# Adapter-conditioned linear layer, then shared and top-two routed experts

A Trainium2 kernel in raw Bass, and a series of changes to it. Each change is traced through the code, then its result is given.

The kernel handles 4096 tokens as 16 chunks of 256: a conditioning product with masked low-rank adapters, a residual with two shared experts, and 16 routed experts over sorted tokens. Operands are split into high and low fp16 halves by the scalar and vector engines, and the tensor engine combines them in passes into eight PSUM banks. The sync engine streams chunks through reused SBUF places such as `xres`, `arena` and `rows`, while GpSimd does partition maxima, gathers and constants. The first six chunks' shared sums go to `s_dram` and come back later; the other ten are finished in `late`. Each engine has its own program, ordered against the others by counting semaphores.

## The inputs

The reference program's inputs, by name, type and shape:

~~~text
x: float32 [64, 64, 512]
itok_B_0_6: int32 [64]
L0_cond_W: float32 [512, 512]
L0_cond_A: float32 [8, 16, 512]
L0_cond_Bm: float32 [8, 512, 16]
L0_cond_scalings: float32 [8]
L0_ffn_Wsh_up: float32 [2, 512, 256]
L0_ffn_Wsh_down: float32 [2, 256, 512]
L0_ffn_Wrt_up: float32 [16, 512, 256]
L0_ffn_Wrt_down: float32 [16, 256, 512]
L0_ffn_W_router: float32 [512, 16]
~~~

## The kernel

This version passes the check below. Parts that the changes do not touch are left out, as marked.

~~~python
from contextlib import ExitStack
import concourse.bass as bass
from concourse import mybir
F32 = mybir.dt.float32
BF16 = mybir.dt.bfloat16
F16 = mybir.dt.float16
I32 = mybir.dt.int32
U32 = mybir.dt.uint32
ALU = mybir.AluOpType
ACT = mybir.ActivationFunctionType
AX_X = mybir.AxisListType.X
RMAX = bass.bass_isa.ReduceOp.max
P = 128
B, S, H = 64, 64, 512
TOK = B * S
HK = H // P
D = 256
DM = D // P
E_SH, E_RT = 2, 16
K_TOP = 2
N_AD, RANK = 8, 16
AR = N_AD * RANK
assert AR == P
CHUNK = 256
NT = CHUNK // P
NB = CHUNK // S
NC = TOK // CHUNK
TT = TOK // P
EM = E_SH * DM
EARLY = 6
LATE = NC - EARLY
AHEAD = range(EARLY + 2, EARLY + 6)
NJ = (TOK * K_TOP + E_RT * (P - 1)) // P
NJ_2 = NJ // 2
NJ_ALL = NJ + 1
assert NJ % 2 == 1
GRP = 8
NG = TT // GRP * K_TOP
WU, WD = HK * D, DM * H
UP_HI, UP_LO, DN_HI, DN_LO = 0, WU, 2 * WU, 2 * WU + WD
WE = 2 * (WU + WD)
SPLITS = 2 * (E_RT + 1)
A_HALF = NC // 2
SCALED = LIN_W, LIN_A, SH_UP, SH_DN, RT_UP, RT_DN, C_EARLY, C_ALL = range(8)
SH_FIRST, SH_REST, ROUTED = range(3)
EXP_ONE = 1 << 23
TOP = 14
BIAS = 127
HEAD = 2 * (TOP + 1) + H.bit_length() - 1 - (TOP + 1)
assert EARLY == NC - EARLY - 4 and EARLY <= A_HALF and NC % 4 == 0 and NC == E_RT and EM == HK and NG == 8
def adaln_moe_kernel(nc, xT, x_rows, idx, WT, AT, BmT, scal, sh_up, sh_dn, rt_w, w_r, out):
    ctx = ExitStack()
    with ctx:
        def sb(name, shape, dt=F32):
            return ctx.enter_context(nc.sbuf_tensor(name, shape, dt))
        def sem(name):
            return ctx.enter_context(nc.semaphore(name))
        def sems(name, n=2):
            return [sem(f"{name}{s}") for s in range(n)]
        xc_dram = nc.dram_tensor("xc_dram", [TOK, H], F32, kind="Internal").ap()
        xcT_dram = nc.dram_tensor("xcT_dram", [NC, P, HK * CHUNK], F32, kind="Internal").ap()
        s_dram = nc.dram_tensor("s_dram", [TOK, H], F32, kind="Internal").ap()
        r_dram = nc.dram_tensor("r_dram", [NJ * P, H], F32, kind="Internal").ap()
        shw = sb("shw", [P, E_SH, WE], F16)
        rtw = sb("rtw", [P, E_RT + 1, WE], F16)
        def arrived(e):
            return rtw[:, bass.ds(e, 1), :].rearrange("p a n -> p (a n)").bitcast(F32)
        w_place, a_place = 13, 14
        w_in = arrived(w_place).rearrange("p (k h) -> p k h", k=HK)
        at_in = arrived(a_place)[:, 0:HK * AR].rearrange("p (k r) -> p k r", k=HK)
        spare = rtw[:, E_RT, :].bitcast(F32)
        condT_in = spare[:, 0:HK * CHUNK]
        xres = spare[:, HK * CHUNK:].rearrange("p (t h) -> p t h", t=NT)
        act_in = [sb(f"act_in{s}", [P, HK, CHUNK]) for s in range(2)]
        rows = [sb(f"rows{s}", [P, NT, H]) for s in range(2)]
        hid = [sb(f"hid{s}", [P, HK, CHUNK]) for s in range(2)]
        xam = [sb(f"xam{s}", [P, CHUNK]) for s in range(2)]
        actT = [v[:].rearrange("p k t -> p (k t)").bitcast(F16).rearrange("p (a k t) -> p a k t", a=2, k=HK) for v in act_in]
        hidT = [v[:].rearrange("p k t -> p (k t)").bitcast(F16).rearrange("p (a k t) -> p a k t", a=2, k=EM) for v in hid]
        arena = sb("arena", [P, HK * CHUNK])
        tmp = sb("tmp", [P, EM * CHUNK])
        mid = [tmp[:, s * D:(s + 1) * D] for s in range(2)]
        xp = [v[:].bitcast(F16).rearrange("p (a k t) -> p a k t", a=2, k=HK) for v in (tmp, arena)]
        midT = [tmp[:, (2 + s) * D:(3 + s) * D].bitcast(F16).rearrange("p (a m t) -> p a m t", a=2, m=DM) for s in range(2)]
        region = sb("region", [P, HK * H + HK * AR + H + HK * E_RT])
        def carve(sizes):
            at, views = 0, []
            for shape, dt in sizes:
                n = 1
                for d in shape:
                    n *= d
                words = n * (4 if dt is F32 else 2) // 4
                v = region[:, at:at + words]
                at += words
                if dt is not F32:
                    v = v.bitcast(dt)
# ... lines 97 to 110 left out
        late = rtw[:].rearrange("p e n -> p (e n)").bitcast(F32)
        assert (NC + 4 * K_TOP) * NT * H + (2 * HK + EM) * CHUNK <= E_RT * WE // 2
        def sum_rows(c, n=1):
            return late[:, bass.ds(c * NT * H, n * NT * H)].rearrange("p (t h) -> p t h", h=H)
        def routed_row(slot, r, t):
            at = ((NC + slot * K_TOP + r) * NT + t) * H
            return late[:, at:at + H]
        ident = sb("ident", [P, P])
        lower = sb("lower", [P, P], BF16)
        ones = sb("ones", [P, P], BF16)
        iota_p = xam[1][:].bitcast(F16).rearrange("p (l n) -> p l n", n=GRP // 2)
        iota_e = sb("iota_e", [P, E_RT])
# ... lines 123 to 139 left out
        words = TT * E_RT // 2
        oh = [arena[:, r * words:(r + 1) * words].bitcast(BF16).rearrange("p (t e) -> p t e", t=TT) for r in range(K_TOP + 1)]
        oh_sum = oh.pop()
        at = (K_TOP + 1) * words
        hi_i, lo_i = [arena[:, at + n * K_TOP * TT:at + (n + 1) * K_TOP * TT].bitcast(I32)
                      .rearrange("p (r t) -> p r t", r=K_TOP) for n in range(2)]
        at += 2 * K_TOP * TT
        hi_f, lo_f = [arena[:, at + n * K_TOP * TT // 2:at + (n + 1) * K_TOP * TT // 2].bitcast(F16)
                      .rearrange("p (r t) -> p r t", r=K_TOP) for n in range(2)]
        cnt_i = sb("cnt_i", [P, E_RT], I32)
# ... lines 150 to 165 left out
        scale = sb("scale", [P, len(SCALED)], I32)
        unscale = sb("unscale", [P, len(SCALED)], I32)
        un_up, to_mid, un_dn = sb("un_up", [P, 3]), sb("to_mid", [P, 3]), sb("un_dn", [P, 3])
        x_max = [sb(f"x_max{s}", [P, 1]) for s in range(2)]
        x_max_all = [sb(f"x_max_all{s}", [P, 1]) for s in range(2)]
        x_expo = [sb(f"x_expo{s}", [P, 1], I32) for s in range(2)]
        x_unscale = [sb(f"x_unscale{s}", [P, 1], I32) for s in range(2)]
        x_scale = [sb(f"x_scale{s}", [P, 1], I32) for s in range(2)]
        un_cond = [sb(f"un_cond{s}", [P, 1]) for s in range(2)]
        w_to_a = sb("w_to_a", [P, 1])
        def col(v, n):
            return v[:, n:n + 1]
        slot_idx = [sb(f"slot_idx{s}", [P, 1], I32) for s in range(2)]
        bank = [ctx.enter_context(nc.psum_tensor(f"bank{i}", [P, 512], F32)) for i in range(8)]
        XA, COND, XPOSE, LOGIT = bank[0], bank[1:3] + bank[6:8], bank[3:5], bank[5]
        PRE, TOT, INV, TILE_E = bank[6], bank[7], bank[0], bank[5]
        UP, DOWN = bank[1:3], bank[3:5]
        R_XT, R_UP, R_MT, R_DN = [bank[0], bank[5]], bank[6:8], bank[2:0:-1], bank[3:5]
        w_adapters, w_mask, w_cond, w_shared = sem("w_adapters"), sem("w_mask"), sem("w_cond"), sem("w_shared")
        w_loaded = sems("w_loaded", E_RT)
        lot_max_ready, lot_sum_ready, largest_ready, reduced, scale_ready, un_ready = (
            sem("lot_max_ready"), sem("lot_sum_ready"), sem("largest_ready"), sem("reduced"), sem("scale_ready"), sem("un_ready"))
        w_half, w_split, c_chunk_ready = sem("w_half"), sem("w_split"), sem("c_chunk_ready")
        ahead_loaded = sem("ahead_loaded")
        condT_loaded, condT_half, actT_ready = sems("condT_loaded"), sem("condT_half"), sem("actT_ready")
        hid_half, hid_ready = sem("hid_half"), sem("hid_ready")
        xgT_half, midT_half = sem("xgT_half"), sem("midT_half")
        iotas, masks, consts = sem("iotas"), sem("masks"), sem("consts")
        sort_iotas, val_found = sem("sort_iotas"), sem("val_found")
        v_step = sem("v_step")
        lin_half, lin_split = sem("lin_half"), sem("lin_split")
        x_max_found, x_max_ready, x_reduced = sem("x_max_found"), sem("x_max_ready"), sem("x_reduced")
        x_expo_ready, x_scale_ready = sem("x_expo_ready"), sem("x_scale_ready")
        x_half, x_split = sem("x_half"), sem("x_split")
        act_loaded, act_used = sems("act_loaded"), sem("act_used")
        xa_ready, xam_ready = sem("xa_ready"), sem("xam_ready")
        cond_ready, rows_ready = sem("cond_ready"), sem("rows_ready")
        xpose_ready, condT_ready = sem("xpose_ready"), sem("condT_ready")
        rows_stored, condT_stored = sems("rows_stored"), sems("condT_stored")
        logit_ready, logit_copied, best_ready = sem("logit_ready"), sem("logit_copied"), sem("best_ready")
        place_found, top_ready = sem("place_found"), sem("top_ready")
        onehot_ready, prefix_ready = sem("onehot_ready"), sem("prefix_ready")
        shifted_ready, exp_ready = sem("shifted_ready"), sem("exp_ready")
        tile_col_ready, tile_row_ready = sem("tile_col_ready"), sem("tile_row_ready")
        place_ready, place_used, sorted_ready = sem("place_ready"), sem("place_used"), sem("sorted_ready")
        up_ready, gelu_ready = sem("up_ready"), sem("gelu_ready")
        down_ready, shared_ready = sem("down_ready"), sem("shared_ready")
        x_loaded = sem("x_loaded")
        idx_first, idx_ready = sem("idx_first"), sem("idx_ready")
        xg_loaded = sems("xg_loaded")
        xgT_psum, xgT_ready = sem("xgT_psum"), sem("xgT_ready")
        r_up_ready, r_gelu_ready = sem("r_up_ready"), sem("r_gelu_ready")
        midT_psum, midT_ready = sem("midT_psum"), sem("midT_ready")
        r_dn_ready, rrow_ready = sem("r_dn_ready"), sem("rrow_ready")
        rrow_stored = sems("rrow_stored")
        y_loaded, e_loaded, c_r_loaded = sems("y_loaded"), sems("e_loaded"), sems("c_r_loaded", 4)
        half_weighed, weighed, e_half_weighed, e_weighed = (
            sem("half_weighed"), sem("weighed"), sem("e_half_weighed"), sem("e_weighed"))
        out_stored, e_stored = sem("out_stored"), sem("e_stored")
        block = ctx.enter_context(nc.Block())
        def flat(ap):
            return ap.rearrange("p k t -> p (k t)")
        def chunk_rows(dram, c):
            return dram[bass.ds(c * CHUNK, CHUNK), :].rearrange("(t p) h -> p t h", p=P)
        def chunk_T(dram, c):
            return dram[bass.ds(c, 1)].rearrange("a p n -> p (a n)")
        def tile_rows(dram, n):
            return dram[bass.ds(n * P, P), :]
        def early_condT(c):
            if c == 0:
                return tmp[:]
            return region[:, HK * H:HK * H + HK * CHUNK] if c % 2 == 0 and c < EARLY else condT_in
        def late_condT(s, c=None):
            if c in AHEAD:
                return (arena[:], xres.rearrange("p t h -> p (t h)"),
                        *[v[:].rearrange("p t h -> p (t h)") for v in rows])[c - AHEAD[0]]
            at = (NC + 4 * K_TOP + s) * NT * H
            return late[:, at:at + HK * CHUNK]
        def late_tmp(s):
            at = (NC + 4 * K_TOP + 2) * NT * H
            return late[:, at:at + EM * CHUNK] if s else tmp[:]
        def by_block(v):
            return v.rearrange("p (k t) -> p k t", k=HK)
        def shared_w(u):
            at, n = ((UP_HI, UP_LO), (DN_HI, DN_LO))[u], (WU, WD)[u]
            return (lambda a: shw[:, :, at[a]:at[a] + n], (arrived(0), spare)[u].rearrange("p (e n) -> p e n", e=E_SH),
                    (SH_UP, SH_DN)[u])
        @block.sync
        def _(sp):
# ... lines 255 to 267 left out
            def load_x_ahead(c, s, first=False):
                if first:
                    sp.wait_ge(act_used, 2)
                else:
                    sp.wait_ge(x_split, c)
                sp.dma_start(flat(act_in[1 - s][:]), chunk_T(xT, c + 3)).then_inc(act_loaded[1 - s], 16)
            def store_cond(c, s):
                sp.wait_ge(rows_ready, NT * c + NT)
                sp.dma_start(chunk_rows(xc_dram, c), rows[s][:]).then_inc(rows_stored[s], 16)
                sp.wait_ge(condT_ready, NT * c + NT)
                sp.dma_start(chunk_T(xcT_dram, c), flat(hid[s][:])).then_inc(condT_stored[s], 16)
            def cond_chunk(i, s, more=True):
                if more:
                    load_x_ahead(2 * i + s, s)
                store_cond(2 * i + s, s)
# ... lines 283 to 301 left out
            def load_condT(c, s, place):
                sp.dma_start(place, chunk_T(xcT_dram, c)).then_inc(condT_loaded[s], 16)
            def load_x(c):
                sp.dma_start(xres, chunk_rows(x_rows, c)).then_inc(x_loaded, 16)
            sp.wait_ge(condT_stored[0], 16)
            sp.wait_ge(act_used, NC - 1)
            load_condT(0, 0, early_condT(0))
            cond_chunk(A_HALF - 1, 0, more=False)
            sp.wait_ge(w_split, SPLITS)
            sp.wait_ge(condT_stored[1], 16)
            load_condT(1, 1, early_condT(1))
            load_x(0)
            cond_chunk(A_HALF - 1, 1, more=False)
            for s in range(2):
                sp.wait_ge(condT_stored[s], 16 * A_HALF)
            def next_condT(c):
                sp.wait_ge(actT_ready, c - 1 if c < EARLY else c)
                load_condT(c, c % 2, early_condT(c))
            def store_early_sums(c):
                sp.wait_ge(shared_ready, NT * c + NT)
                sp.dma_start(chunk_rows(s_dram, c), rows[c % 2][:]).then_inc(rows_stored[c % 2], 16)
                if c + 1 < EARLY:
                    load_x(c + 1)
            sp.wait_ge(cond_ready, TT)
            for c in range(2, 5):
                next_condT(c)
            store_early_sums(0)
            next_condT(5)
            for c in range(1, 3):
                store_early_sums(c)
            next_condT(EARLY)
            for c in range(3, EARLY):
                store_early_sums(c)
            next_condT(EARLY + 1)
            sp.wait_ge(sorted_ready, 1)
            sp.wait_ge(shared_ready, NT * EARLY)
            for c in AHEAD:
                if c >= AHEAD[2]:
                    sp.wait_ge(rows_stored[c % 2], 16 * (A_HALF + EARLY // 2))
                sp.dma_start(late_condT(c % 2, c), chunk_T(xcT_dram, c)).then_inc(ahead_loaded, 16)
            def store_r(j, s):
                sp.wait_ge(rrow_ready, j + 1)
                sp.dma_start(tile_rows(r_dram, j), rrow[s]).then_inc(rrow_stored[s], 16)
            with sp.Fori(0, NJ_2) as i:
                for s in range(2):
                    store_r(2 * i + s, s)
            store_r(NJ - 1, 0)
            def load_y(c, s):
                sp.dma_start(sum_rows(c), chunk_rows(x_rows, c)).then_inc(y_loaded[s], 16)
            def late_loads(i, s):
                sp.wait_ge(actT_ready, 2 * i + s + 1)
                if 2 * i + s + 2 not in AHEAD:
                    load_condT(2 * i + s + 2, s, late_condT(s))
                sp.wait_ge(y_loaded[s], 16 * (i - EARLY // 2 + 1))
                load_y(2 * i + s + 2, s)
            def store_sums(c):
                sp.wait_ge(weighed, c - EARLY + 1)
                sp.wait_ge(shared_ready, NT * c + NT)
                sp.dma_start(chunk_rows(out, c), sum_rows(c)).then_inc(out_stored, 16)
            def load_early(k, s):
                sp.dma_start(sum_rows(k), chunk_rows(s_dram, k)).then_inc(e_loaded[s], 16)
            sp.wait_ge(r_dn_ready, NJ)
            for s in range(2):
# ... lines 365 to 367 left out
            for s in range(2):
                load_early(s, s)
            store_sums(EARLY)
            for i in range(EARLY // 2 + 1, A_HALF - 2):
                for s in range(2):
                    late_loads(i, s)
                    sp.wait_ge(e_loaded[s], 16 * (i - EARLY // 2))
                    load_early(2 * i + s - EARLY, s)
                    store_sums(2 * i + s - 1)
            def store_early(k, n):
                sp.wait_ge(e_weighed, k + n)
                sp.dma_start(out[k * CHUNK:(k + n) * CHUNK, :].rearrange("(t p) h -> p t h", p=P),
                             sum_rows(k, n)).then_inc(e_stored, 16)
            for s in range(2):
                late_loads(A_HALF - 2, s)
            store_early(0, 2)
            for s in range(2):
                store_sums(NC - 5 + s)
            store_sums(NC - 3)
            store_sums(NC - 2)
            for s in range(2):
                sp.wait_ge(c_r_loaded[2 + s], K_TOP * NT * 16 * (EARLY // 2 + 1))
            store_early(2, EARLY - 2)
            sp.wait_ge(weighed, LATE)
            for n in range(TT - NT, TT):
                sp.wait_ge(shared_ready, n + 1)
                sp.dma_start(tile_rows(out, n), sum_rows(NC - 1)[:, n % NT, :]).then_inc(out_stored, 16)
            sp.wait_ge(out_stored, 16 * (LATE + NT - 1))
            sp.wait_ge(e_stored, 2 * 16)
        @block.gpsimd
        def _(pool):
            nc.gpsimd.iota(part_i[:], [[0, 1]], base=0, channel_multiplier=1).then_inc(iotas, 1)
            nc.gpsimd.iota(iota_e[:], [[1, E_RT]], base=0, channel_multiplier=0,
                           allow_small_or_imprecise_dtypes=True).then_inc(iotas, 1)
            nc.gpsimd.iota(tok_no[:], [[P, TT]], base=-TOK // 2, channel_multiplier=1,
                           allow_small_or_imprecise_dtypes=True).then_inc(iotas, 1)
            nc.gpsimd.memset(ident[:], 0.0).then_inc(masks, 1)
            nc.gpsimd.memset(ones[:], 1.0).then_inc(masks, 1)
            nc.gpsimd.memset(lower[:], 1.0).then_inc(masks, 1)
            pool.wait_ge(masks, 3)
            nc.gpsimd.affine_select(out=ident[:], in_=ident[:], compare_op=ALU.not_equal, fill=1.0, base=0,
                                    pattern=[[-1, P]], channel_multiplier=1).then_inc(consts, 1)
            nc.gpsimd.affine_select(out=lower[:], in_=lower[:], compare_op=ALU.is_gt, fill=0.0, base=0,
                                    pattern=[[1, P]], channel_multiplier=-1).then_inc(consts, 1)
            def reduce_max(n, a, b):
                pool.wait_ge(largest_ready, n)
                nc.gpsimd.partition_all_reduce(largest_all[:, a:b], largest[:, a:b], P, RMAX).then_inc(reduced, 1)
            def x_reduce(c, s):
                pool.wait_ge(x_max_ready, c - 1)
                nc.gpsimd.partition_all_reduce(x_max_all[s][:], x_max[s][:], P, RMAX).then_inc(x_reduced, 1)
            reduce_max(1, LIN_W, SH_UP)
            reduce_max(2, SH_UP, RT_UP)
            pool.wait_ge(scale_ready, 1)
            for c in range(2, NC):
                x_reduce(c, c % 2)
                if c == NC // 2 + 1:
                    reduce_max(3, RT_UP, C_ALL)
            reduce_max(4, C_ALL, C_ALL + 1)
            pool.wait_ge(onehot_ready, 1)
            nc.gpsimd.iota(iota_j, [[1, NJ_ALL], [0, GRP]], base=0, channel_multiplier=0,
                           allow_small_or_imprecise_dtypes=True).then_inc(sort_iotas, 1)
            nc.gpsimd.iota(iota_p, [[1, P], [0, GRP // 2]], base=0, channel_multiplier=0,
                           allow_small_or_imprecise_dtypes=True).then_inc(sort_iotas, 1)
            pool.wait_ge(sorted_ready, 1)
            for s in range(2):
                pool.wait_ge(rows_stored[s], 16 * A_HALF)
            def gather(i, s, first):
                j = 2 * i + s
                copied = idx_first if first else idx_ready
                if not first:
                    pool.wait_ge(xgT_psum, j - 1)
                nc.gpsimd.tensor_copy(slot_idx[s][:], tok[:, bass.ds(j, 1)]).then_inc(copied, 1)
                pool.wait_ge(sorted_ready, 1)
                pool.wait_ge(copied, j + 1 if first else j - 1)
                nc.gpsimd.indirect_dma_start(
                    out=xg[s], out_offset=None, in_=xc_dram,
                    in_offset=bass.IndirectOffsetOnAxis(ap=slot_idx[s][:].bitcast(U32), axis=0),
                ).then_inc(xg_loaded[s], 16)
# ... lines 446 to 451 left out
            def gather_back(c, slot, used=None, before=0):
                if used is not None:
                    pool.wait_ge(used, before)
                for r in range(K_TOP):
                    for t in range(NT):
                        n = c * NT + t
                        nc.gpsimd.indirect_dma_start(
                            out=routed_row(slot, r, t), out_offset=None, in_=r_dram,
                            in_offset=bass.IndirectOffsetOnAxis(ap=pos[:, r, n:n + 1].bitcast(U32), axis=0),
# ... lines 461 to 476 left out
        def _(act):
            def high(dst, src, n):
                nc.scalar.activation(dst, src, ACT.Copy, scale=col(scale, n).bitcast(F32)).then_inc(w_half, 1)
            def high_shared(u):
                part, place, n = shared_w(u)
                nc.scalar.activation(part(0), place, ACT.Copy, scale=col(scale, n).bitcast(F32)).then_inc(w_half, 1)
            def high_routed(e):
                act.wait_ge(w_split, 2 * e + 1)
                high(rtw[:, bass.ds(e, 1), UP_HI:UP_HI + WU].rearrange("p a n -> p (a n)"), arrived(e + 1)[:, 0:WU], RT_UP)
                act.wait_ge(w_split, 2 * e + 2)
                high(rtw[:, bass.ds(e, 1), DN_HI:DN_HI + WD].rearrange("p a n -> p (a n)"), arrived(e + 1)[:, WU:], RT_DN)
# ... lines 488 to 509 left out
            def high_linear(dst, src, n):
                nc.scalar.activation(dst, src, ACT.Copy, scale=col(scale, n).bitcast(F32)).then_inc(lin_half, 1)
            def high_x(c, s):
                act.wait_ge(x_scale_ready, c - 1)
                act.wait_ge(act_used, c - 1)
                nc.scalar.activation(xp[s][:, 0], act_in[s][:], ACT.Copy, scale=x_scale[s][:].bitcast(F32)).then_inc(x_half, 1)
            def cond_rows(i, s, first=False):
# ... lines 517 to 520 left out
                for t in range(NT):
                    act.wait_ge(cond_ready, NT * c + t + 1)
                    if first:
                        ins = nc.scalar.copy(rows[s][:, t, :], COND[NT * s + t][:])
                    else:
                        ins = nc.scalar.activation(rows[s][:, t, :], COND[NT * s + t][:], ACT.Copy, scale=un_cond[s][:])
                    ins.then_inc(rows_ready, 1)
            def cond_T(c, i, s, first=False):
                if not first:
                    act.wait_ge(condT_stored[s], 16 * i)
                for t in range(NT):
                    act.wait_ge(xpose_ready, NT * c + t + 1)
                    nc.scalar.copy(hid[s][:, :, t * P:(t + 1) * P],
                                   XPOSE[t][:].rearrange("p (k t) -> p k t", k=HK)).then_inc(condT_ready, 1)
            def cond_step(i, s, first=False):
                c = 2 * i + s
                cond_T(c - 1, i - 1 + s, 1 - s, first)
                cond_rows(i, s, first and s)
# ... lines 539 to 588 left out
            def gelus(c, s, n=SH_REST, early=False, blocks=range(EM)):
# ... lines 590 to 594 left out
                for em in blocks:
                    act.wait_ge(up_ready, EM * c + em + 1)
                    nc.scalar.activation(place[:, em * CHUNK:(em + 1) * CHUNK], UP[em % 2][:, 0:CHUNK], ACT.Gelu,
                                         scale=col(un_up, n)).then_inc(gelu_ready, 1)
            def high_hid(c, s, n=SH_REST, early=False):
# ... lines 600 to 606 left out
            act.wait_ge(un_ready, 1)
            gelus(0, 0, SH_FIRST, early=True, blocks=range(1))
            cond_T(NC - 1, A_HALF - 1, 1)
            high_condT(1, 1, C_EARLY, early=True)
            gelus(0, 0, SH_FIRST, early=True, blocks=range(1, EM))
            high_hid(0, 0, SH_FIRST, early=True)
            gelus(1, 1, SH_FIRST, early=True, blocks=range(1))
            high_condT(2, 0, C_EARLY, early=True)
            gelus(1, 1, SH_FIRST, early=True, blocks=range(1, EM))
            high_hid(1, 1, SH_FIRST, early=True)
            high_condT(3, 1, C_EARLY, early=True)
            act.wait_ge(shifted_ready, 1)
# ... lines 619 to 621 left out
            for c in range(2, EARLY):
                gelus(c, c % 2, SH_FIRST, early=True)
                high_hid(c, c % 2, SH_FIRST, early=True)
                if c + 2 < EARLY:
                    high_condT(c + 2, c % 2, C_EARLY, early=True)
            act.wait_ge(un_ready, 3)
            def r_gelu(j, s):
                act.wait_ge(r_up_ready, j + 1)
                nc.scalar.activation(mid[s], R_UP[s][:, 0:D], ACT.Gelu, scale=col(un_up, ROUTED)).then_inc(r_gelu_ready, 1)
            def r_high(j, s):
                act.wait_ge(xgT_psum, j + 1)
                nc.scalar.activation(xgT[s][:, 0], R_XT[s][:].rearrange("p (k t) -> p k t", k=HK), ACT.Copy,
                                     scale=col(scale, C_ALL).bitcast(F32)).then_inc(xgT_half, 1)
            def r_rows(j, i, s, first=False):
                if not first:
                    act.wait_ge(rrow_stored[s], 16 * i)
                act.wait_ge(r_dn_ready, j + 1)
                nc.scalar.activation(rrow[s], R_DN[s][:], ACT.Copy, scale=col(un_dn, ROUTED)).then_inc(rrow_ready, 1)
            def r_step(j, i, s, first=False):
                r_gelu(j, s)
                r_high(j + 2, s)
                if not (first and j == 0):
                    r_rows(j - 1, i - 1 + s, 1 - s, first and j < 3)
# ... lines 645 to 658 left out
            def late_step(c, s):
                gelus(c + 1, 1 - s)
                high_condT(c + 2, s)
                high_hid(c + 1, 1 - s)
# ... lines 663 to 671 left out
        def _(dve):
            steps = [0]
            def link(ins):
                steps[0] += 1
                ins.then_inc(v_step, 1)
                dve.wait_ge(v_step, steps[0])
# ... lines 678 to 683 left out
            def mask_xa(c, s):
                dve.wait_ge(xa_ready, c + 1)
                nc.vector.tensor_tensor(
                    xam[s][:].rearrange("p (b t) -> p b t", b=NB), XA[:, 0:CHUNK].rearrange("p (b t) -> p b t", b=NB),
                    mask[:, bass.ds(c * NB, NB)].unsqueeze(2).to_broadcast([P, NB, S]), ALU.mult,
                ).then_inc(xam_ready, 1)
# ... lines 690 to 703 left out
            def row_max(c, s):
                dve.wait_ge(rows_ready, NT * c + NT)
                nc.vector.tensor_reduce(c_chunk[:, bass.ds(c, 1)], rows[s][:].rearrange("p t h -> p (t h)"), AX_X, ALU.max,
                                        apply_absolute_value=True).then_inc(c_chunk_ready, 1)
            def lot_maxima(at):
                e = 4 * at[0] + at[1]
                dve.wait_ge(w_loaded[e], 16)
                nc.vector.tensor_reduce(lot_max[:, :, bass.ds(e, 1)].rearrange("p u a -> p (u a)"),
                                        arrived(e + 1).rearrange("p (u n) -> p u n", u=2), AX_X, ALU.max,
                                        apply_absolute_value=True).then_inc(lot_max_ready, 1)
            def scales(n, a, b):
                dve.wait_ge(reduced, n)
                link(nc.vector.tensor_scalar(expo[:, a:b], largest_all[:, a:b].bitcast(I32), 255 * EXP_ONE, None, ALU.bitwise_and))
                link(nc.vector.tensor_scalar(neg_expo[:, a:b], expo[:, a:b], float(30 * EXP_ONE), -1.0, ALU.max, ALU.mult))
                link(nc.vector.tensor_scalar(unscale[:, a:b], neg_expo[:, a:b], -1.0, float(-TOP * EXP_ONE), ALU.mult, ALU.add))
                nc.vector.tensor_scalar(scale[:, a:b], neg_expo[:, a:b], float((TOP + 2 * BIAS) * EXP_ONE), None,
                                        ALU.add).then_inc(scale_ready, 1)
            def result_scales(n, c, up, dn):
                link(nc.vector.tensor_tensor(col(un_up, n), col(unscale, c).bitcast(F32), col(unscale, up).bitcast(F32), ALU.mult))
                nc.vector.tensor_scalar(col(to_mid, n).bitcast(I32), col(un_up, n).bitcast(I32), -1.0,
                                        float((2 * BIAS - HEAD) * EXP_ONE), ALU.mult, ALU.add)
                nc.vector.scalar_tensor_tensor(col(un_dn, n), col(un_up, n), float(1 << HEAD), col(unscale, dn).bitcast(F32),
                                               ALU.mult, ALU.mult).then_inc(un_ready, 1)
            def low(dst, src, n, hi, half):
                dve.wait_ge(w_half, half)
                nc.vector.scalar_tensor_tensor(dst, src, col(scale, n).bitcast(F32), hi, ALU.mult, ALU.subtract).then_inc(w_split, 1)
            def low_routed(e):
                def part(at):
                    return rtw[:, bass.ds(e, 1), at:at + WU].rearrange("p a n -> p (a n)")
                low(part(UP_LO), arrived(e + 1)[:, 0:WU], RT_UP, part(UP_HI), 2 * e + 3)
                low(part(DN_LO), arrived(e + 1)[:, WU:], RT_DN, part(DN_HI), 2 * e + 4)
            def x_largest(i, s):
                dve.wait_ge(act_loaded[s], 16 * (i + 1))
                nc.vector.tensor_reduce(x_max[s][:], flat(act_in[s][:]), AX_X, ALU.max, apply_absolute_value=True).then_inc(x_max_found, 1)
                dve.wait_ge(x_max_found, 2 * i + s - 1)
                nc.vector.tensor_scalar(x_max[s][:].bitcast(I32), x_max[s][:].bitcast(I32), 255 * EXP_ONE, None,
                                        ALU.bitwise_and).then_inc(x_max_ready, 1)
# ... lines 741 to 748 left out
            def x_low(c, s):
                dve.wait_ge(x_half, c - 1)
                nc.vector.tensor_tensor(un_cond[s][:], x_unscale[s][:].bitcast(F32), col(unscale, LIN_W).bitcast(F32), ALU.mult)
                nc.vector.scalar_tensor_tensor(xp[s][:, 1], act_in[s][:], x_scale[s][:].bitcast(F32), xp[s][:, 0],
                                               ALU.mult, ALU.subtract).then_inc(x_split, 1)
            def low_shared(u):
                part, place, n = shared_w(u)
                if u:
                    dve.wait_ge(lot_sum_ready, 3)
                low(part(1), place, n, part(0), u + 1)
# ... lines 759 to 773 left out
            def low_linear(dst, src, n, hi, half):
                dve.wait_ge(lin_half, half)
                nc.vector.scalar_tensor_tensor(dst, src, col(scale, n).bitcast(F32), hi, ALU.mult, ALU.subtract).then_inc(lin_split, 1)
# ... lines 777 to 780 left out
            nc.vector.tensor_reduce(col(largest, LIN_A), arrived(a_place)[:, 0:HK * AR], AX_X, ALU.max,
                                    apply_absolute_value=True).then_inc(largest_ready, 1)
            scales(1, LIN_W, SH_UP)
            dve.wait_ge(w_shared, 2 * 16)
            nc.vector.tensor_reduce(col(largest, SH_UP), arrived(0), AX_X, ALU.max, apply_absolute_value=True)
            nc.vector.tensor_reduce(col(largest, SH_DN), spare, AX_X, ALU.max,
                                    apply_absolute_value=True).then_inc(largest_ready, 1)
# ... lines 788 to 795 left out
            search_step(0, 1, [(0, 0)], masked=True)
            scales(2, SH_UP, RT_UP)
            search_step(1, 0, [(0, 2)])
            search_step(1, 1, [(1, 0)])
# ... lines 800 to 806 left out
            dve.wait_ge(lot_sum_ready, E_RT // 2)
            nc.vector.tensor_reduce(largest[:, RT_UP:RT_DN + 1], lot_max[:], AX_X, ALU.max)
            nc.vector.tensor_reduce(col(largest, C_EARLY), c_chunk[:, 0:EARLY], AX_X, ALU.max).then_inc(largest_ready, 1)
            scales(3, RT_UP, C_ALL)
            result_scales(SH_FIRST, C_EARLY, SH_UP, SH_DN)
            def low_condT(c, s, place=None, n=C_ALL):
                dve.wait_ge(condT_half, c + 1)
                nc.vector.scalar_tensor_tensor(actT[s][:, 1], by_block(place or late_condT(s, c)), col(scale, n).bitcast(F32),
                                               actT[s][:, 0], ALU.mult, ALU.subtract).then_inc(actT_ready, 1)
            def low_early(c):
                low_condT(c, c % 2, early_condT(c), C_EARLY if c < EARLY else C_ALL)
            def low_early_hid(c):
                dve.wait_ge(hid_half, c + 1)
                nc.vector.scalar_tensor_tensor(hidT[c % 2][:, 1], by_block(tmp[:]), col(to_mid, SH_FIRST),
                                               hidT[c % 2][:, 0], ALU.mult, ALU.subtract).then_inc(hid_ready, 1)
            def add_x(c, tiles=range(NT)):
                s = c % 2
                dve.wait_ge(x_loaded, 16 * (c + 1))
                dve.wait_ge(rows_stored[s], 16 * (A_HALF + c // 2))
                for t in tiles:
                    dve.wait_ge(down_ready, NT * c + t + 1)
                    nc.vector.scalar_tensor_tensor(rows[s][:, t, :], DOWN[t][:], col(un_dn, SH_FIRST), xres[:, t, :],
                                                   ALU.mult, ALU.add).then_inc(shared_ready, 1)
            def low_step(i, s, more=True):
                c = 2 * i + s
                mask_xa(c, s)
                row_max(c - 1, 1 - s)
                if c + 1 < NC:
                    x_low(c + 1, 1 - s)
                if more:
                    x_largest(i + 1, s)
                if c + 1 == NC:
                    low_early(0)
                low_routed(2 * c - NC)
                if more:
                    x_scales(c + 2, s)
                low_routed(2 * c - NC + 1)
                top(c - 1, 1 - s)
# ... lines 845 to 929 left out
            scales(4, C_ALL, C_ALL + 1)
            result_scales(SH_REST, C_ALL, SH_UP, SH_DN)
            result_scales(ROUTED, C_ALL, RT_UP, RT_DN)
            for g in range(6, NG):
                places(g)
            dve.wait_ge(place_used, NG)
            nc.vector.tensor_scalar(tok[:], INV[:, 0:NJ_ALL], float(TOK // 2), None, ALU.add).then_inc(sorted_ready, 1)
            add_x(3, range(1))
            low_early(5)
# ... lines 939 to 942 left out
            def low_xgT(j, s):
                dve.wait_ge(xgT_half, j + 1)
                nc.vector.scalar_tensor_tensor(xgT[s][:, 1], R_XT[s][:].rearrange("p (k t) -> p k t", k=HK),
                                               col(scale, C_ALL).bitcast(F32), xgT[s][:, 0], ALU.mult, ALU.subtract).then_inc(xgT_ready, 1)
            def split_midT(j, s):
                dve.wait_ge(midT_psum, j + 1)
                src = R_MT[s][:, 0:D].rearrange("p (m t) -> p m t", m=DM)
                nc.vector.tensor_scalar(midT[s][:, 0], src, col(to_mid, ROUTED), None, ALU.mult).then_inc(midT_half, 1)
                dve.wait_ge(midT_half, j + 1)
                nc.vector.scalar_tensor_tensor(midT[s][:, 1], src, col(to_mid, ROUTED), midT[s][:, 0],
                                               ALU.mult, ALU.subtract).then_inc(midT_ready, 1)
# ... lines 954 to 971 left out
            def low_hid(c, s):
                dve.wait_ge(hid_half, c + 1)
                nc.vector.scalar_tensor_tensor(hidT[s][:, 1], by_block(late_tmp(s)), col(to_mid, SH_REST),
                                               hidT[s][:, 0], ALU.mult, ALU.subtract).then_inc(hid_ready, 1)
            def add_routed(c, r, slot, signal):
                for t in range(NT):
                    y = sum_rows(c)[:, t, :]
                    last = nc.vector.scalar_tensor_tensor(y, routed_row(slot, r, t), gate[:, r, bass.ds(c * NT + t, 1)], y,
                                                          ALU.mult, ALU.add)
                last.then_inc(signal, 1)
            def weigh(c, slot, m, n, half, done):
                dve.wait_ge(c_r_loaded[slot], K_TOP * NT * 16 * m)
                add_routed(c, 0, slot, half)
                dve.wait_ge(half, n)
                add_routed(c, 1, slot, done)
            def weigh_late(i, s, last=False):
                m = i - EARLY // 2 + 1
                dve.wait_ge(y_loaded[s], 16 * m)
                slot, nth = (2 + s, EARLY // 2 + 1) if last else (s, m)
                weigh(2 * i + s, slot, nth, 2 * i + s - EARLY + 1, half_weighed, weighed)
            def add_shared(c, first=False):
# ... lines 993 to 996 left out
                for t in range(NT):
                    dve.wait_ge(down_ready, NT * c + t + 1)
                    y = sum_rows(c)[:, t, :]
                    nc.vector.scalar_tensor_tensor(y, DOWN[t][:], col(un_dn, SH_REST), y, ALU.mult, ALU.add).then_inc(shared_ready, 1)
            low_hid(EARLY, 0)
            low_condT(EARLY + 2, 0)
# ... lines 1003 to 1025 left out
        def _(pe):
            mm = nc.tensor.matmul
            PASSES = ((0, 0), (0, 1), (1, 0))
# ... lines 1029 to 1051 left out
            def adapter_products(c, s):
                pe.wait_ge(xam_ready, c + 1)
                for t in range(NT):
                    mm(COND[NT * s + t][:], xam[s][:, t * P:(t + 1) * P], bmt, start=False, stop=True).then_inc(cond_ready, 1)
# ... lines 1056 to 1091 left out
            def prefix_products():
                pe.wait_ge(onehot_ready, 1)
                mm(PRE[:], lower[:], oh_sum[:].rearrange("p t e -> p (t e)"), start=True, stop=True)
                mm(TOT[:], ones[:], oh_sum[:].rearrange("p t e -> p (t e)"), start=True, stop=True).then_inc(prefix_ready, 1)
            def tile_expert_product():
                pe.wait_ge(tile_col_ready, 1)
                mm(TILE_E[0:1, 0:NJ_ALL + 2], tile_col[:], ident[:, 0:NJ_ALL + 2], start=True, stop=True).then_inc(tile_row_ready, 1)
            def inversion_products(g):
                pe.wait_ge(place_ready, g + 1)
                for n in range(GRP):
                    last = mm(INV[:, 0:NJ_ALL], in_part[g % 2][:, :, n], in_val[g % 2][:, :, n],
                              start=(g == 0 and n == 0), stop=(g == NG - 1 and n == GRP - 1))
                last.then_inc(place_used, 1)
# ... lines 1105 to 1167 left out
            def r_experts(i):
                return nc.values_load_multi_w_load_instructions(
                    tile_e[0:1, bass.ds(i, 1), 0:4].rearrange("p a m -> p (a m)"), engines=(mybir.EngineType.PE,), min_val=0, max_val=E_RT - 1,
                    skip_runtime_bounds_check_because="a count of experts, cut off at the last one by the vector engine")[1]
# ... lines 1172 to 1198 left out
            pe.wait_ge(w_split, SPLITS)
            pe.wait_ge(sorted_ready, 1)
            pe.wait_ge(gelu_ready, EM * EARLY)
            def r_round(i, first=False):
# ... lines 1203 to 1249 left out
def kernel(x, itok_B_0_6, L0_cond_W, L0_cond_A, L0_cond_Bm, L0_cond_scalings, L0_ffn_Wsh_up, L0_ffn_Wsh_down,
# ... lines 1251 to 1254 left out
    def blocks(w, e, k, n):
        return np.ascontiguousarray(np.asarray(w).reshape(e, k, P, n).transpose(2, 0, 1, 3))
# ... lines 1257 to 1274 left out
    args = [nc.dram_tensor(name, v.shape, mybir.dt.from_np(v.dtype), kind="ExternalInput").ap()
            for name, v in arrays.items()]
    out = nc.dram_tensor("out", [TOK, H], F32, kind="ExternalOutput").ap()
# ... lines 1278 to 1281 left out
~~~

## The check

Each version is built for the chip and then run in the instruction-level simulator with its race detector on. The run must end, and the outputs must be finite and agree with the reference within bounds. A version can fail by a data race (a PSUM bank conflict among them), a semaphore race, a deadlock, NaN or inf, wrong values, a read of memory that it has not written, or a refusal by the build. The simulator fills memory that was never written with NaN and refuses most reads of bytes that still belong to an earlier tile.

## Change 1, to the kernel above

~~~diff
--- before.py
+++ after.py
@@ -78,6 +78,7 @@
         actT = [v[:].rearrange("p k t -> p (k t)").bitcast(F16).rearrange("p (a k t) -> p a k t", a=2, k=HK) for v in act_in]
         hidT = [v[:].rearrange("p k t -> p (k t)").bitcast(F16).rearrange("p (a k t) -> p a k t", a=2, k=EM) for v in hid]
         arena = sb("arena", [P, HK * CHUNK])
+        x_last = arena[:].rearrange("p (t h) -> p t h", t=NT)
         tmp = sb("tmp", [P, EM * CHUNK])
         mid = [tmp[:, s * D:(s + 1) * D] for s in range(2)]
         xp = [v[:].bitcast(F16).rearrange("p (a k t) -> p a k t", a=2, k=HK) for v in (tmp, arena)]
@@ -210,7 +211,7 @@
         place_ready, place_used, sorted_ready = sem("place_ready"), sem("place_used"), sem("sorted_ready")
         up_ready, gelu_ready = sem("up_ready"), sem("gelu_ready")
         down_ready, shared_ready = sem("down_ready"), sem("shared_ready")
-        x_loaded = sem("x_loaded")
+        x_loaded, x_last_loaded = sem("x_loaded"), sem("x_last_loaded")
         idx_first, idx_ready = sem("idx_first"), sem("idx_ready")
         xg_loaded = sems("xg_loaded")
         xgT_psum, xgT_ready = sem("xgT_psum"), sem("xgT_ready")
@@ -320,7 +321,7 @@
             def store_early_sums(c):
                 sp.wait_ge(shared_ready, NT * c + NT)
                 sp.dma_start(chunk_rows(s_dram, c), rows[c % 2][:]).then_inc(rows_stored[c % 2], 16)
-                if c + 1 < EARLY:
+                if c + 1 < EARLY - 1:
                     load_x(c + 1)
             sp.wait_ge(cond_ready, TT)
             for c in range(2, 5):
@@ -329,6 +330,8 @@
             next_condT(5)
             for c in range(1, 3):
                 store_early_sums(c)
+            sp.wait_ge(sorted_ready, 1)
+            sp.dma_start(x_last, chunk_rows(x_rows, EARLY - 1)).then_inc(x_last_loaded, 16)
             next_condT(EARLY)
             for c in range(3, EARLY):
                 store_early_sums(c)
@@ -821,11 +824,15 @@
                                                hidT[c % 2][:, 0], ALU.mult, ALU.subtract).then_inc(hid_ready, 1)
             def add_x(c, tiles=range(NT)):
                 s = c % 2
-                dve.wait_ge(x_loaded, 16 * (c + 1))
+                if c == EARLY - 1:
+                    dve.wait_ge(x_last_loaded, 16)
+                else:
+                    dve.wait_ge(x_loaded, 16 * (c + 1))
+                x_in = x_last if c == EARLY - 1 else xres
                 dve.wait_ge(rows_stored[s], 16 * (A_HALF + c // 2))
                 for t in tiles:
                     dve.wait_ge(down_ready, NT * c + t + 1)
-                    nc.vector.scalar_tensor_tensor(rows[s][:, t, :], DOWN[t][:], col(un_dn, SH_FIRST), xres[:, t, :],
+                    nc.vector.scalar_tensor_tensor(rows[s][:, t, :], DOWN[t][:], col(un_dn, SH_FIRST), x_in[:, t, :],
                                                    ALU.mult, ALU.add).then_inc(shared_ready, 1)
             def low_step(i, s, more=True):
                 c = 2 * i + s
~~~

The change loads the residual rows of chunk `EARLY - 1` into `x_last`, a view of `arena`, once `sorted_ready` is raised, and has `add_x` read them there. Two things are to be checked: whether `arena` has no other live use between that load and the last `add_x` read, and whether `sorted_ready` can be raised without anything the sync engine issues after waiting for it.

`arena` has 1024 words per partition. `xp[1]` fills it, and the sort then uses words 0 to 959: three one-hot views of 256, two of 64, two of 32. The sync engine has already passed `sp.wait_ge(cond_ready, TT)`, the count of the last `adapter_products`. `sorted_ready` follows `dve.wait_ge(place_used, NG)`, and the eighth `place_used` comes from `inversion_products(7)`, which consumes the last group of places. The next writer is the `AHEAD` load of chunk 8, behind `shared_ready` 12, whose last two counts are raised by `add_x(5)` itself. `x_last_loaded` 16 orders the load before those reads, so `arena` is free for it throughout.

Behind the new wait comes `next_condT(EARLY)`, which waits for `actT_ready` 6. The sixth count is raised by `low_early(5)`, placed on the vector queue after the `sorted_ready` instruction. The sync engine therefore never got past that line before `sorted_ready`, and the new wait closes no circle. `xres` still receives chunks 0 to 4, and 80 on `x_loaded` is what `add_x(4)` asks for.

Verdict: it passes the check.

Result: the version passed the check.

## Change 2, on top of change 1

~~~diff
--- before.py
+++ after.py
@@ -832,7 +832,7 @@
                 dve.wait_ge(rows_stored[s], 16 * (A_HALF + c // 2))
                 for t in tiles:
                     dve.wait_ge(down_ready, NT * c + t + 1)
-                    nc.vector.scalar_tensor_tensor(rows[s][:, t, :], DOWN[t][:], col(un_dn, SH_FIRST), x_in[:, t, :],
+                    nc.vector.scalar_tensor_tensor(rows[s][:, t, :], DOWN[t][:], col(un_dn, SH_FIRST), xres[:, t, :],
                                                    ALU.mult, ALU.add).then_inc(shared_ready, 1)
             def low_step(i, s, more=True):
                 c = 2 * i + s
~~~

The change makes `add_x` read its residual rows from `xres` for every early chunk, leaving the load into `x_last` and the `x_last_loaded` wait in place. Two things are to be checked: whether `xres` holds the rows of chunk `EARLY - 1` when `add_x(EARLY - 1)` reads it, and whether the `AHEAD` load into `xres` waits until that read is done.

`load_x(0)` is issued outright, and `store_early_sums(c)` issues `load_x(c + 1)` only while `c + 1 < EARLY - 1`, so c = 0 to 3 bring chunks 1 to 4 into `xres`. The rows of chunk 5 go to `arena` by `sp.dma_start(x_last, chunk_rows(x_rows, EARLY - 1))`. For c = 5, `add_x` waits for `x_last_loaded` 16 and then reads `xres[:, t, :]`, last filled by `load_x(4)`; `x_in` is set and not read. Tokens 1280 to 1535 are given the residual rows of tokens 1024 to 1279.

The `AHEAD` load of chunk 9 into `xres` stands behind `sp.wait_ge(shared_ready, NT * EARLY)`, which is 12. Counts 11 and 12 are raised by these two reads, so the load follows them and nothing races.

Every byte read is written and ordered, but it belongs to the wrong chunk. `store_early_sums(5)` puts the sums in `s_dram`, and `load_early` and `store_early(2, EARLY - 2)` carry them to `out`, with 256 tokens off by the difference of two residual rows.

Verdict: it gives wrong values.

Result: the version gave wrong values.

~~~text
output 0 (64, 64, 512): relative error 6.278e-02 (under 2e-2 is asked for); farthest at (21, 0, 283): 4.371251583099365 for -2.6243810653686523
~~~

## Change 3, on top of change 1

~~~diff
--- before.py
+++ after.py
@@ -321,7 +321,7 @@
             def store_early_sums(c):
                 sp.wait_ge(shared_ready, NT * c + NT)
                 sp.dma_start(chunk_rows(s_dram, c), rows[c % 2][:]).then_inc(rows_stored[c % 2], 16)
-                if c + 1 < EARLY - 1:
+                if c + 1 < EARLY:
                     load_x(c + 1)
             sp.wait_ge(cond_ready, TT)
             for c in range(2, 5):
~~~

The change restores the bound in `store_early_sums`, so `load_x(EARLY - 1)` also fills `xres`, while `add_x(EARLY - 1)` still reads `x_last`. Two things are to be checked: whether every read of chunk `EARLY - 2` in `xres` ends before that load starts, and whether that load has landed before the `AHEAD` load writes `xres`.

`store_early_sums(4)` waits for `shared_ready` 10 before it issues `load_x(5)`. Counts 9 and 10 are raised by the two `scalar_tensor_tensor` instructions of `add_x(4)`, which read both tiles of chunk 4 from `xres`. Those reads are finished when the load starts.

`load_x(5)` is the sixth DMA on `x_loaded` and takes it from 80 to 96. `add_x(5)` takes the branch `if c == EARLY - 1:`, waits for `x_last_loaded` 16 and reads `x_last`, so the highest count any `add_x` asks of `x_loaded` is 80, in `add_x(4)`. In the `AHEAD` loop the second chunk, 9, is loaded into `xres`. Before it the sync engine waits for `sorted_ready` 1 and `shared_ready` 12; counts 11 and 12 come from `add_x(5)`, which never waited for `load_x(5)`.

Both DMAs sit on the sync queue, but the Trainium skill (DMA: Bandwidth & Descriptors) says that a shared queue does not order completion. They write the same 1024 words per partition, and no wait between them covers `x_loaded` 96: a data race, in which residual rows can land over chunk 9's transposed rows.

Verdict: it fails with a data race.

Result: the version failed with a data race.

~~~text
RaceCondition: Single-core race (core 0)
WRITE(rtw) without proper synchronization with prior op WRITE(rtw) that updates x_loaded to 96, but this WRITE only waited on x_loaded >= 80. Both are SDMA packets (numbered per (queue, engine) ring, over the whole run, in the order their producers registered them): prior is packets on HWDGE queue of SP (qSPDynamicHW) engines 0,1,2,3,4,5,6,7,8,9,10,11,12,13,14,15 (#90 on engine 0); current is packets on HWDGE queue of SP (qSPDynamicHW) engines 0,1,2,3,4,5,6,7,8,9,10,11,12,13,14,15 (#94 on engine 0): same ring (engine 0), but no packet from #90 up to (not including) #94 carries DMB or WB, and a [cut]
[cut]
~~~
